# MoE token gather for experts 2 to 7: piecewise indirect DMA and VectorE block transposes in place of TensorE transposes, with a re-ordered hidden dimension in the w13 weights

A Trainium2 kernel in raw Bass, reviewed for correctness before it was run.

## The reference

~~~python
import numpy as np
import jax
import jax.numpy as jnp
def _softmax(x, axis=-1):
    return jax.nn.softmax(x, axis=axis)
def _gelu(x):
    return jax.nn.gelu(x, approximate=True)
def _silu(x):
    return jax.nn.silu(x)
def _sigmoid(x):
    return jax.nn.sigmoid(x)
def _layernorm(x, axis=-1, eps=1e-05):
    m = jnp.mean(x, axis=axis, keepdims=True)
    v = jnp.var(x, axis=axis, keepdims=True)
    return (x - m) / jnp.sqrt(v + eps)
def _scatter_add(tgt, idx, src, axis=0):
    return tgt.at[idx].add(src)
def _segment_sum(src, seg, n):
    return jax.ops.segment_sum(src, seg, n)
kernel_name = 'mk_seq_preln_d1_jaxref_r8_dae108'
def setup_inputs(seed: int=0):
    np.random.seed(seed)
    _w = jnp.asarray
    def _L0_attn_setup():
        import jax, jax.numpy as jnp
        import numpy as np
        HIDDEN = 512
        HEADS = 32
        D_K = HIDDEN // HEADS
        key = jax.random.key(seed)
        ks = jax.random.split(key, 5)
        scale = 1.0 / np.sqrt(HIDDEN)
        x = jax.random.normal(ks[0], (2, 256, HIDDEN), dtype=jnp.float32)
        w_q = jax.random.uniform(ks[1], (HIDDEN, HIDDEN), jnp.float32, -scale, scale)
        w_k = jax.random.uniform(ks[2], (HIDDEN, HIDDEN), jnp.float32, -scale, scale)
        w_v = jax.random.uniform(ks[3], (HIDDEN, HIDDEN), jnp.float32, -scale, scale)
        w_o = jax.random.uniform(ks[4], (HIDDEN, HIDDEN), jnp.float32, -scale, scale)
        return {'x': x, 'w_q': w_q, 'w_k': w_k, 'w_v': w_v, 'w_o': w_o}
    _L0_attn_in = _L0_attn_setup()
    def _L0_ffn_setup():
        import jax, jax.numpy as jnp
        import numpy as np
        H, F, E, K = (512, 800, 8, 2)
        B, S = (1, 64)
        key = jax.random.key(seed)
        k0, k1, k2, k3, k4 = jax.random.split(key, 5)
        x = jax.random.normal(k0, (B, S, H), dtype=jnp.float32)
        gate_w = jax.random.normal(k1, (E, H), dtype=jnp.float32) * 0.02
        w1 = jax.random.normal(k2, (E, F, H), dtype=jnp.float32) * 0.02
        w3 = jax.random.normal(k3, (E, F, H), dtype=jnp.float32) * 0.02
        w2 = jax.random.normal(k4, (E, H, F), dtype=jnp.float32) * 0.02
        return {'x': x, 'gate_w': gate_w, 'w1': w1, 'w2': w2, 'w3': w3}
    _L0_ffn_in = _L0_ffn_setup()
    _d = {'L0_attn_x': _L0_attn_in['x'], 'L0_attn_w_q': _L0_attn_in['w_q'], 'L0_attn_w_k': _L0_attn_in['w_k'], 'L0_attn_w_v': _L0_attn_in['w_v'], 'L0_attn_w_o': _L0_attn_in['w_o'], 'L0_ffn_gate_w': _L0_ffn_in['gate_w'], 'L0_ffn_w1': _L0_ffn_in['w1'], 'L0_ffn_w2': _L0_ffn_in['w2'], 'L0_ffn_w3': _L0_ffn_in['w3']}
    _x0 = _d['L0_attn_x']
    _d['L0_attn_x'] = jax.random.normal(jax.random.fold_in(jax.random.key(seed), 1), (2, 512, 512), dtype=_x0.dtype)
    del _x0
    return _d
def reference(L0_attn_x, L0_attn_w_q, L0_attn_w_k, L0_attn_w_v, L0_attn_w_o, L0_ffn_gate_w, L0_ffn_w1, L0_ffn_w2, L0_ffn_w3):
    def _L0_attn_ref(x, w_q, w_k, w_v, w_o):
        import jax, jax.numpy as jnp
        import numpy as np
        HIDDEN = 512
        HEADS = 32
        D_K = HIDDEN // HEADS
        B, S, _ = x.shape
        def proj(w):
            y = jnp.einsum('bsd,ed->bse', x, w)
            return y.reshape(B, S, HEADS, D_K).transpose(0, 2, 1, 3)
        q, k, v = (proj(w_q), proj(w_k), proj(w_v))
        scores = jnp.einsum('bhqd,bhkd->bhqk', q, k) / jnp.sqrt(jnp.float32(D_K))
        attn = jax.nn.softmax(scores, axis=-1)
        out = jnp.einsum('bhqk,bhkd->bhqd', attn, v)
        out = out.transpose(0, 2, 1, 3).reshape(B, S, HIDDEN)
        return jnp.einsum('bse,oe->bso', out, w_o)
    def _L0_ffn_ref(x, gate_w, w1, w2, w3):
        import jax, jax.numpy as jnp
        import numpy as np
        H, F, E, K = (512, 800, 8, 2)
        B, S = (1, 64)
        b, s, h = x.shape
        xt = x.reshape(-1, h)
        T = xt.shape[0]
        logits = xt @ gate_w.T
        probs = jax.nn.softmax(logits, axis=-1)
        top_vals, top_idx = jax.lax.top_k(probs, K)
        top_vals = top_vals / jnp.sum(top_vals, axis=-1, keepdims=True)
        w_full = jnp.zeros((T, E), dtype=xt.dtype).at[jnp.arange(T)[:, None], top_idx].add(top_vals)
        h1 = jnp.einsum('th,efh->tef', xt, w1)
        h3 = jnp.einsum('th,efh->tef', xt, w3)
        act = jax.nn.silu(h1) * h3
        expert_out = jnp.einsum('tef,ehf->teh', act, w2)
        y = jnp.einsum('te,teh->th', w_full, expert_out)
        return y.reshape(b, s, h)
    x = L0_attn_x
    x = x + _L0_attn_ref(_layernorm(x, axis=-1), L0_attn_w_q, L0_attn_w_k, L0_attn_w_v, L0_attn_w_o)
    x = x + _L0_ffn_ref(_layernorm(x, axis=-1), L0_ffn_gate_w, L0_ffn_w1, L0_ffn_w2, L0_ffn_w3)
    return x
_drawn_inputs = setup_inputs
def setup_inputs(seed=0):
    import zlib
    import numpy as np
    out = dict(_drawn_inputs(seed))
    spreads = {}
    factors = {'L0_attn_w_q': 5.831,
     'L0_attn_w_k': 4.907,
     'L0_attn_w_v': 3.023,
     'L0_attn_w_o': 3.0,
     'L0_ffn_gate_w': 3.956,
     'L0_ffn_w1': 3.502,
     'L0_ffn_w2': 3.421,
     'L0_ffn_w3': 3.413}
    for name, (base, spread) in spreads.items():
        noise = np.random.default_rng([zlib.crc32(name.encode()), seed]).standard_normal(out[name].shape)
        drawn = base * np.exp(spread * noise) if base else spread * noise
        out[name] = jnp.asarray(drawn.astype(out[name].dtype))
    for name, factor in factors.items():
        out[name] = (out[name] * factor).astype(out[name].dtype)
    return out
~~~

## The kernel before

This version passed the check below.

Parts that the change does not touch are left out, as marked.

~~~python
import concourse.bass as bass
from concourse import mybir
from contextlib import ExitStack
P = 128
B, S, HID = 2, 512, 512
NH, D = 32, 16
T = B * S
NT = T // P
TPB = S // P
HC = HID // P
E, F, TOPK = 8, 800, 2
FC = -(-F // P)
FTAIL = F - (FC - 1) * P
STACK = 3 * FTAIL
GH = 4
NG = B * NH // GH
UNITS = 8
PROD = 3
ROWS = PROD * D
HALF = 64
BLOCK = 32
RING = 4
SUBS = 3
CAP_0 = 2 * P
CAP = 302
STEP = 12
CAP_MORE = 2 * P
CAPS = [CAP_0] + [CAP - STEP * n for n in range(E - 1)]
EXTRA = 7
MT = E + EXTRA
THIRDS = sum(c > 2 * P for c in CAPS)
LAST = E - 1
AHEAD = 28
FILL = {57: (0, 0, 2), 58: (0, 2, 3), 59: (0, 3, 4), 60: (1, 0, 1), 61: (1, 1, 2), 62: (1, 2, 3), 63: (1, 3, 4)}
MORE_AT = SUBS * LAST + 2
NSUB = MORE_AT + 2 * EXTRA
UNIT = 2 * HC * P
TUNIT = 2 * HC * FTAIL
NU = FC
LOADS = ((0, 2), (2, 4), (4, NU))
W13 = (FC - 1) * UNIT + TUNIT
PARTS = 3
EPS = 1e-5
def moe_layer(nc: bass.Bass, x, wq, wk, wv, wo, gw, w13, w2, w2t, out):
    f32, f32r, bf16 = mybir.dt.float32, mybir.dt.float32r, mybir.dt.bfloat16
    fp16 = mybir.dt.float16
    i32, u32 = mybir.dt.int32, mybir.dt.uint32
    ALU, ACT, AX = mybir.AluOpType, mybir.ActivationFunctionType, mybir.AxisListType
    xn2_dram = nc.dram_tensor("xn2_rows", [1 + T, HID], f32, kind="Internal").ap()
    ctx = ExitStack()
    with ctx:
        def sem(name):
            return ctx.enter_context(nc.semaphore(name))
        def sb(c, name, shape, dt=f32):
            return c.enter_context(nc.sbuf_tensor(name, shape, dt))
# ... lines 56 to 178 left out
        tokens = sb(ctx, "tokens", [P, TOPK, NT])
        parts = sb(ctx, "parts", [P, PARTS, TOPK, NT], bf16)
        token_of = sb(ctx, "token_of", [P, TOPK, NT, NSUB], fp16)
        weight_of = sb(ctx, "weight_of", [P, TOPK, NT, PARTS, NSUB], bf16)
        w_rest = sb(ctx, "w_rest", [P, 2, TOPK, NT])
        weight_parts = sb(ctx, "weight_parts", [P, PARTS, NSUB])
        inv = sb(ctx, "inv", [P, 2, NSUB])
        empty = sb(ctx, "empty", [P, NSUB])
        from_row = sb(ctx, "from_row", [P, NSUB], u32)
        to_row = sb(ctx, "to_row", [P, NSUB], u32)
        from_now = sb(ctx, "from_now", [P, SUBS], u32)
        to_now = sb(ctx, "to_now", [P, SUBS], u32)
        carrier = sb(ctx, "carrier", [P, SUBS + 1])
        passed = sb(ctx, "passed", [P, E, E])
        tile_f = sb(ctx, "tile_f", [P, MT])
        tile_i = sb(ctx, "tile_i", [P, MT], i32)
        more_i = sb(ctx, "more_i", [P, 1], i32)
        new_f = sb(ctx, "new_f", [P, MT])
        new_i = sb(ctx, "new_i", [P, MT], i32)
        ps4 = ctx.enter_context(nc.psum_tensor("ps4", [P, 4, 512], f32))
        ps2 = ctx.enter_context(nc.psum_tensor("ps2", [P, 2, 512], f32))
        ps_o = ctx.enter_context(nc.psum_tensor("ps_o", [P, 512], f32))
        ps_m = ctx.enter_context(nc.psum_tensor("ps_m", [P, 512], f32))
        banks = [ps4[:, i, :] for i in range(4)] + [ps2[:, i, :] for i in range(2)] + [ps_o[:, :], ps_m[:, :]]
        NB = len(banks)
# ... lines 204 to 247 left out
        s_op, s_res, s_xn2, s_t2, s_t2e, s_lg = (sem(n) for n in ("s_op", "s_res", "s_xn2", "s_t2", "s_t2e", "s_lg"))
        s_lsh, s_lex, s_pick, s_rank, s_slot = (sem(n) for n in ("s_lsh", "s_lex", "s_pick", "s_rank", "s_slot"))
        s_w13 = [sem(f"s_w13_{q}") for q in range(len(LOADS))]
        s_w2 = sem("s_w2")
        s_hi13, s_lo13 = sem("s_hi13"), sem("s_lo13")
        s_hi2 = sem("s_hi2")
        s_lo2 = [sem(f"s_lo2_{h}") for h in range(3)]
        s_xg = [sem(f"s_xg{m}") for m in range(SUBS)]
        s_xt, s_xh, s_xl = (sem(n) for n in ("s_xt", "s_xh", "s_xl"))
        s_ug, s_up, s_silu, s_act = (sem(n) for n in ("s_ug", "s_up", "s_silu", "s_act"))
        s_ah, s_al = (sem(n) for n in ("s_ah", "s_al"))
        s_tail_lo, s_tail_sum = sem("s_tail_lo"), sem("s_tail_sum")
        s_down, s_yt, s_yr, s_ye = (sem(n) for n in ("s_down", "s_yt", "s_yr", "s_ye"))
        s_last = sem("s_last")
        s_add = [sem(f"s_add{m}") for m in range(SUBS)]
        s_now, s_sent = sem("s_now"), sem("s_sent")
        N_CONST = 18
        jobs = []
        for b in range(B):
# ... lines 267 to 286 left out
        def job_read(eng, n):
            if jobs[n][0] in "tqk":
                eng.wait_ge(s_jd, d_count[n])
            eng.wait_ge(s_ja, a_count[n])
        def head_at(g, j, rows):
            at, slot, row = (g // 2) % RING, 2 * (g % 2) + j // 2, HALF * (j % 2)
            return [t[at][row:row + rows, slot, :] for t in (qs, ks)]
# ... lines 294 to 315 left out
        def cap_of(i):
            return CAPS[i] if isinstance(i, int) else CAP_MORE
        def subs_of(i):
            return -(-cap_of(i) // P)
        def rows_of_sub(i, m):
            return min(P, cap_of(i) - m * P)
        def thirds(i):
            return sum(subs_of(n) == SUBS for n in range(i)) if isinstance(i, int) else THIRDS
        def subs_ahead(i):
            return 2 * i + thirds(i)
        def sub_at(i):
            return SUBS * i if isinstance(i, int) else 2 * (i - E) + MORE_AT
        def by_rows(i):
# ... lines 329 to 331 left out
        def downs_done(eng, i):
            if not isinstance(i, int) or i and by_rows(i - 1):
                eng.wait_ge(s_last, 2 * rows_tiles(i))
            elif i:
                eng.wait_ge(s_down, HC * thirds(i))
        def y_bank(i, m):
            return ps2[:, m, :] if by_rows(i) else (ps_o[:, :], ps2[:, 0, :], ps2[:, 1, :])[m]
        def landed(i, m):
            return i if m < 2 else thirds(i)
        def unit_at(u):
            return u * UNIT, UNIT if u < NU - 1 else TUNIT
        def rows_bank(i, m):
            return (ps_m[:, :], ps2[:, 0, :], ps2[:, 1, :])[m] if isinstance(i, int) and i == 0 else (
                ps_m[:, :], ps_o[:, :])[m % 2]
        def max_bank(g, what):
            return max_banks[turn_of[g, what] % 3]
        def max_bank_free(eng, g, what):
            n = turn_of[g, what] - 3
            if n >= 0:
# ... lines 351 to 358 left out
        def _(sp):
# ... lines 360 to 369 left out
            for m in range(SUBS):
                sp.dma_start(out[T + m * P:T + (m + 1) * P, :], rec_row[:, :]).then_inc(s_init, 16)
            sp.dma_start(xn2_dram[0:1, :], rec_row[0:1, :]).then_inc(s_rows, 16)
            def ready(pair):
                if pair != 1:
# ... lines 375 to 481 left out
            for m in range(SUBS):
                sp.wait_ge(s_add[m], 16 * landed(E, m))
        @block.gpsimd
        def _(pool):
            pool.memset(idle_b[:, :], 1.0).then_inc(s_idle, 1)
            pool.memset(ident[:, :], 0.0).then_inc(s_zero, 1)
            pool.memset(before_b[:, :], 1.0).then_inc(s_zero, 1)
            pool.memset(rec_row[:, :], 0.0).then_inc(s_zero, 1)
# ... lines 490 to 511 left out
            pool.iota(key_bias[:, 1:E], pattern=[[-1, E - 1]], base=E - 1, channel_multiplier=0,
                      allow_small_or_imprecise_dtypes=True).then_inc(s_const, 1)
            pool.memset(key_bias[:, 0:1], float(2 * E * T)).then_inc(s_const, 1)
            pool.memset(cap_bias[:, 1:E], float(CAP + STEP)).then_inc(s_const, 1)
            pool.memset(cap_bias[:, 0:1], float(CAP_0)).then_inc(s_const, 1)
            pool.iota(token_parts[:, 0, :, :], pattern=[[0, TOPK], [P, NT]], base=0, channel_multiplier=0,
                      allow_small_or_imprecise_dtypes=True).then_inc(s_const, 1)
# ... lines 519 to 535 left out
            for c in range(NG // 2 - 1):
                pool.wait_ge(s_sh, c + 1)
                for done in s_oc:
                    pool.wait_ge(done, 16 * (c + 1))
                pool.tensor_tensor(o_all[:, c, :], o_all[:, c, :], rec_all[:, :], ALU.mult).then_inc(s_on, 1)
                pool.wait_ge(s_on, c + 1)
                pool.tensor_copy(o_hi[:, c, :], o_all[:, c, :]).then_inc(s_oh, 1)
                pool.wait_ge(s_oh, c + 1)
                pool.tensor_tensor(o_lo[:, c, :], o_all[:, c, :], o_hi[:, c, :].bitcast(f32),
                                   ALU.subtract).then_inc(s_ol, 1)
                if c == 4:
                    pool.wait_ge(s_wo, 16)
                    for n in range(HC):
                        pool.tensor_copy(wo_hi[:, n, :], wo_sb[:, n, :]).then_inc(s_woh, 1)
                    for n in range(HC):
                        pool.wait_ge(s_woh, n + 1)
                        pool.tensor_tensor(wo_lo[:, n, :], wo_sb[:, n, :], wo_hi[:, n, :].bitcast(f32),
                                           ALU.subtract).then_inc(s_wol, 1)
            pool.wait_ge(s_pv, 2 * TPB * NG)
            pool.memset(w2_sb[:, FC - 1, :], 0.0).then_inc(s_tail, 1)
            def gather(at, i):
                for m in range(subs_of(i)):
                    rows = rows_of_sub(i, m)
                    pool.indirect_dma_start(
                        out=xg[0:rows, m, :], out_offset=None, in_=xn2_dram[:, :],
                        in_offset=bass.IndirectOffsetOnAxis(ap=at[0:rows, m:m + 1], axis=0)).then_inc(s_xg[m], 16)
            def rows_in(i, count):
                n = subs_of(i)
                pool.tensor_copy(from_now[:, 0:n], from_row[:, bass.ds(sub_at(i), n)]).then_inc(s_now, 1)
                pool.wait_ge(s_now, count)
                pool.tensor_tensor(carrier[:, SUBS:], dump_1[:, 0:1], dump_1[:, 0:1], ALU.add)
                gather(from_now, i)
            def add_rows(i, count):
                n = subs_of(i)
                pool.tensor_copy(to_now[:, 0:n], to_row[:, bass.ds(sub_at(i), n)]).then_inc(s_now, 1)
                pool.wait_ge(s_now, count)
                for m in range(n):
                    rows = rows_of_sub(i, m)
                    pool.wait_ge(s_ye, subs_ahead(i) + m + 1)
                    pool.tensor_tensor(carrier[:, m:m + 1], dump_1[:, 0:1], dump_1[:, 0:1], ALU.add)
                    pool.indirect_dma_start(
                        out=out[:, :], out_offset=bass.IndirectOffsetOnAxis(ap=to_now[0:rows, m:m + 1], axis=0),
                        in_=y_sb[0:rows, m, :], in_offset=None, compute_op=ALU.add).then_inc(s_add[m], 16)
            def added(i):
                for m in range(SUBS):
# ... lines 581 to 583 left out
            pool.wait_ge(s_where, 1)
            pool.wait_ge(s_rows, 16 * (1 + B))
            gather(from_row_0, 0)
            pool.tensor_tensor(carrier[:, SUBS:], dump_1[:, 0:1], dump_1[:, 0:1], ALU.add).then_inc(s_sent, 1)
            pool.wait_ge(s_where, 2)
            pool.wait_ge(s_xt, subs_ahead(1))
            rows_in(1, 1)
            for i in range(E):
                if i < E - 2:
                    pool.wait_ge(s_xt, subs_ahead(i + 2))
                    rows_in(i + 2, 2 * i + 2)
                if i == 0:
                    pool.wait_ge(s_where, 3)
                    pool.wait_ge(s_init, 16 * (SUBS + 1))
                added(i)
                add_rows(i, 2 * i + 3 if i < E - 2 else E + i)
            n = tiles_taken(pool)
            with pool.Fori(E, MT) as i:
                with pool.If(i < n):
                    rows_in(i, 2 * i)
                    added(i)
                    add_rows(i, 2 * i + 1)
                    added(i + 1)
        @block.tensor
        def _(pe):
            def three(o, x_hi, x_lo, w_hi, w_lo, start, stop):
                pe.matmul(o, x_hi, w_hi, start=start, stop=False)
                pe.matmul(o, x_hi, w_lo, start=False, stop=False)
                return pe.matmul(o, x_lo, w_hi, start=False, stop=stop)
            def pv(g, kc, q0, q1):
                if not 0 <= g < NG:
# ... lines 615 to 735 left out
            for a, b in steps:
# ... lines 737 to 768 left out
                if b in FILL:
                    projection(*FILL[b])
            def turned(t):
                pe.wait_ge(s_xn2, t + 1)
                max_bank_free(pe, t, "router")
# ... lines 774 to 850 left out
                last.then_inc(s_inv, 1)
            def slot_weights():
                for k in range(TOPK):
                    pe.wait_ge(s_heavy, k + 1)
                    for t in range(NT):
                        last = pe.matmul(ps_m[:, 0:PARTS * NSUB], row_hot[:, k, t, :],
                                         weight_of[:, k, t, :, :].rearrange("p a m -> p (a m)"),
                                         start=(k == 0 and t == 0), stop=(k == TOPK - 1 and t == NT - 1))
                last.then_inc(s_invw, 1)
            def rows_in(i, m):
                rows = rows_of_sub(i, m)
                pe.wait_ge(s_xg[m], 16 * (landed(i, m) + 1))
                if not isinstance(i, int):
                    pe.wait_ge(s_ye, subs_ahead(i))
                if not (isinstance(i, int) and i == 0):
                    pe.wait_ge(s_xl, subs_ahead(i) + max(m - 1, 0))
                for c in range(HC):
                    last = pe.transpose(rows_bank(i, m)[:, c * P:c * P + rows], xg[0:rows, m, c * P:(c + 1) * P],
                                        ident[0:rows, 0:rows])
                last.then_inc(s_xt, 1)
            def first_products(cap):
                for w_part, x_part, ready, ready_0 in ((w13_hi, xgT_hi, s_xh, s_xh_0), (w13_lo, xgT_hi, s_xh, s_xh_0),
                                                       (w13_hi, xgT_lo, s_xl, s_xl_0)):
                    pe.wait_ge(ready, 1)
                    pe.wait_ge(ready_0, 1)
                    for c in range(HC):
                        if c == HC // 2:
                            pe.wait_ge(ready, subs_of(0))
                        last = pe.matmul(ps4[:, 0, 0:cap], w_part[:, c * P:(c + 1) * P], x_part[:, c, 0:cap],
                                         start=(w_part is w13_hi and x_part is xgT_hi and c == 0),
                                         stop=(x_part is xgT_lo and c == HC - 1))
                return last
            def up(i):
# ... lines 884 to 886 left out
                if not first:
                    pe.wait_ge(s_xl, subs_ahead(i) + subs_of(i))
                for u in range(NU):
                    if u == 2 and first:
# ... lines 891 to 929 left out
            def down(i, h):
# ... lines 931 to 933 left out
                elif not first:
                    pe.wait_ge(s_ye, subs_ahead(i - 1) + min(h + 2, subs_of(i - 1)))
                cap = cap_of(i)
                for c in range(FC - 1):
                    if h == 0 and c in (0, FC // 2):
                        pe.wait_ge(s_lo2[c // (FC // 2)], i + 1)
                    if h == 0:
                        pe.wait_ge(s_al, NU * i + c + 1)
# ... lines 942 to 952 left out
                          start=False, stop=True).then_inc(s_down, 1)
            def down_rows(i, m):
                n = rows_of_sub(i, m)
                rows = slice(m * P, m * P + n)
                for c in range(FC - 1):
                    if m == 0 and c in (0, FC // 2):
                        pe.wait_ge(s_lo2[c // (FC // 2)], i + 1)
                    if m == 0:
                        pe.wait_ge(s_al, NU * i + c + 1)
                    if m == 1 and c == FC // 2 and isinstance(i, int) and i < LAST and subs_of(i + 1) == SUBS:
                        rows_in(i + 1, 2)
                    three(y_bank(i, m)[0:n, :], act_hi[:, c, rows], act_lo[:, c, rows], w2_hi[:, c, :],
                          w2_lo[:, c, :], c == 0, False)
            def down_rows_tail(i, m):
                n = rows_of_sub(i, m)
                if m == 0:
                    pe.wait_ge(s_al, NU * (i + 1))
                    pe.wait_ge(s_lo2[2], i + 1)
                pe.matmul(y_bank(i, m)[0:n, :], act_hi[0:STACK, FC - 1, m * P:m * P + n], w2_hi[0:STACK, FC - 1, :],
                          start=False, stop=True).then_inc(s_last, 1)
            def step(i):
                up(i)
                follows = isinstance(i, int) and i < LAST
                if by_rows(i):
                    if not (isinstance(i, int) and i == 0):
                        pe.wait_ge(s_ye, subs_ahead(i))
                    if follows:
                        rows_in(i + 1, 0)
                    down_rows(i, 0)
                    if follows:
                        rows_in(i + 1, 1)
                    down_rows_tail(i, 0)
                    down_rows(i, 1)
                    down_rows_tail(i, 1)
                else:
                    for h in range(HC):
                        if h < subs_of(i + 1):
                            rows_in(i + 1, h)
                        down(i, h)
            pe.wait_ge(s_sorted, 1)
            rows_in(0, 0)
            keep_warm(ps4[:, 1, :], 4)
            pe.wait_ge(s_xg[1], 16)
            for half, done in enumerate((s_xt_0, s_xt)):
                for c in range(2):
                    at = slice((2 * half + c) * P, (2 * half + c + 1) * P)
                    last = pe.transpose(ps2[:, half, c * P:(c + 1) * P], xg[:, 1, at], ident[:, :])
                last.then_inc(done, 1)
            keep_warm(ps4[:, 1, :], 6)
            for i in range(E):
                step(i)
            n = tiles_taken(pe)
            with pe.Fori(E, MT) as i:
                with pe.If(i < n):
                    for m in range(2):
                        rows_in(i, m)
                    step(i)
        @block.scalar
        def _(a):
# ... lines 1012 to 1014 left out
            def weights(which):
                a.wait_ge(s_w[which], 16)
                at = slice(P if which == 0 else 0, HID)
                a.activation(w_hi[which][:, :, at], w_raw[which][:, :, at], ACT.Copy).then_inc(s_wh, 1)
            root(1, 0, 2)
            root(2, 2, TPB)
            a.wait_ge(s_wq0, 16)
            a.activation(w_hi[0][:, :, 0:P], w_raw[0][:, :, 0:P], ACT.Copy).then_inc(s_wqh, 1)
            for n, (kind, b, i) in enumerate(jobs[:-1]):
                o = job_bank[n]
# ... lines 1025 to 1030 left out
                if kind == "t":
                    a.activation(xnT_hi[:, :, i * P:(i + 1) * P], o.rearrange("p (c t) -> p c t", c=HC),
                                 ACT.Copy).then_inc(s_ja, 1)
                elif kind == "v":
                    a.activation(v_ones[:, b * TPB + i, :, :, 0], o.rearrange("p (h d) -> p h d", d=D),
                                 ACT.Copy).then_inc(s_ja, 1)
                else:
                    hi = q_hi if kind == "q" else k_hi
                    a.activation(hi[:, b * HC + i, :], o, ACT.Copy).then_inc(s_ja, 1)
            def raw_out(g, q0, q1):
                a.wait_ge(s_pv, 2 * TPB * (g + 1) - (q1 < S))
# ... lines 1042 to 1044 left out
                a.activation(o_raw[:, g % 2, q0:q1], ps_o[:, q0:q1],
                             ACT.Copy).then_inc(s_or, 2 if q1 - q0 == S else 1)
            whole = [b for at, b in steps if at is None]
            for b in range(TPB * (NG + 1)):
# ... lines 1049 to 1051 left out
                if (s, p) == (0, 1):
                    a.wait_ge(s_job, len(jobs))
                    a.activation(v_ones[:, NT - 1, :, :, 0], ps_o.rearrange("p (h d) -> p h d", d=D),
                                 ACT.Copy).then_inc(s_ja, 1)
                for u in (2 * p, 2 * p + 1):
                    if s < NG:
# ... lines 1058 to 1065 left out
                        a.activation(probs_t[:, kc % 2, 2 * half:2 * half + 2, :], ps4[:, 2 * (n % 2):2 * (n % 2) + 2, :],
                                     ACT.Exp, scale=D ** -0.5).then_inc(s_ex, 1)
            def turned(t):
                a.wait_ge(s_t2, t + 1)
                a.activation(xn2T[:, t, :, :], max_bank(t, "router").rearrange("p (c t) -> p c t", c=HC),
                             ACT.Copy).then_inc(s_t2e, 1)
            def parts_out(n, tiles):
                a.wait_ge(s_part, n + 1)
                a.activation(lg_t[:, n, 0:tiles * P], ps4[:, n, 0:tiles * P], ACT.Copy).then_inc(s_partc, 1)
            def split13(i, u):
                first = isinstance(i, int) and i == 0
# ... lines 1077 to 1080 left out
                if u < NU - 1:
                    a.activation(w13_hi[:, at], w13_sb[:, at], ACT.Copy).then_inc(s_hi13, 1)
                else:
                    a.activation(tail_w[:, :, 0, :], w13_sb[:, at].rearrange("p (c n) -> p c n", c=HC),
                                 ACT.Copy).then_inc(s_hi13, 1)
            root(B + 2, 0, 2)
            a.wait_ge(s_on, NG // 2)
            a.activation(o_hi[:, NG // 2 - 1, :], o_all[:, NG // 2 - 1, :], ACT.Copy).then_inc(s_endh, 1)
            root(B + 3, 2, 3)
            turned(0)
# ... lines 1091 to 1106 left out
            def split2(i, h):
                a.wait_ge(s_w2, 32 * (i + 1))
                downs_done(a, i)
                c = slice(FC // 2, FC) if h else slice(0, FC // 2)
                a.activation(w2_hi[:, c, :], w2_sb[:, c, :], ACT.Copy).then_inc(s_hi2, 1)
            def silu(i, u, cap):
                first = isinstance(i, int) and i == 0
# ... lines 1114 to 1122 left out
                if tail:
                    a.activation(tail_lo[:, 0:cap], ps4[2 * FTAIL:P, 2 * (u % 2), 0:cap], ACT.Copy).then_inc(s_tail_lo, 1)
                    a.wait_ge(s_tail_sum, i + 1)
                    a.activation(gate[FTAIL:2 * FTAIL, u % 2, 0:cap], tail_sum[0:FTAIL, 0:cap],
# ... lines 1127 to 1129 left out
            def inner_hi(i, u, cap):
                a.wait_ge(s_act, NU * i + u + 1)
                downs_done(a, i)
                if u < NU - 1:
                    a.activation(act_hi[:, u, 0:cap], act[:, u % 2, 0:cap], ACT.Copy).then_inc(s_ah, 1)
                else:
                    at = slice(FTAIL, 2 * FTAIL)
                    a.activation(act_hi[0:FTAIL, u, 0:cap], act[at, u % 2, 0:cap], ACT.Copy)
                    a.activation(act_hi[at, u, 0:cap], act[at, u % 2, 0:cap], ACT.Copy).then_inc(s_ah, 1)
            def rows_hi(i, m):
                a.wait_ge(s_xt, subs_ahead(i) + m + 1)
                if not (isinstance(i, int) and i == 0):
                    a.wait_ge(s_up, NU * i)
                rows = rows_of_sub(i, m)
                a.activation(xgT_hi[:, :, m * P:m * P + rows],
                             rows_bank(i, m).rearrange("p (c t) -> p c t", c=HC)[:, :, 0:rows],
                             ACT.Copy).then_inc(s_xh, 1)
            def hidden_out(i, h):
                a.wait_ge(s_down, HC * thirds(i) + h + 1)
                if thirds(i) == 0:
                    a.wait_ge(s_init, 16 * (SUBS + 1))
                else:
                    a.wait_ge(s_yr, SUBS * thirds(i))
                cap = cap_of(i)
                a.activation(yT[:, h, 0:cap], ps2[:, h % 2, 0:cap], ACT.Copy).then_inc(s_yt, 1)
            def y_out(i, m):
                if by_rows(i):
                    a.wait_ge(s_last, 2 * rows_tiles(i) + m + 1)
                else:
                    a.wait_ge(s_yr, SUBS * thirds(i) + m + 1)
                a.wait_ge(s_weight, 1)
                free = landed(i, m)
# ... lines 1162 to 1164 left out
                a.activation(y_sb[0:rows, m, :], y_bank(i, m)[0:rows, :], ACT.Copy,
                             scale=inv[0:rows, 1, bass.ds(sub_at(i) + m, 1)]).then_inc(s_ye, 1)
            def step(i):
                cap = cap_of(i)
# ... lines 1169 to 1200 left out
            for half, (ready, done) in enumerate(((s_xt_0, s_xh_0), (s_xt, s_xh))):
                a.wait_ge(ready, half + 1)
                a.activation(xgT_hi[:, 2 * half:2 * half + 2, P:2 * P],
                             ps2[:, half, 0:2 * P].rearrange("p (c t) -> p c t", c=2), ACT.Copy).then_inc(done, 1)
            for i in range(E):
                step(i)
# ... lines 1207 to 1215 left out
        def _(v):
            chain, norms = [0], [0]
            def link(ins):
                chain[0] += 1
                ins.then_inc(s_dve, 1)
                v.wait_ge(s_dve, chain[0])
            def spread(x, t0, t1):
# ... lines 1223 to 1225 left out
            def variance(t0, t1):
                for t in range(t0, t1):
                    ins = v.bn_aggr(aggr[:, t, :], stats[:, t, :])
                link(ins)
                v.tensor_scalar(rstd[:, t0:t1], aggr[:, t0:t1, 1], EPS, None, ALU.add).then_inc(s_var, 1)
            def scaled(to, x, t0, t1, done):
                norms[0] += 1
                v.wait_ge(s_std, norms[0])
                link(v.reciprocal(rstd[:, t0:t1], rstd[:, t0:t1]))
                for t in range(t0, t1):
                    v.tensor_scalar(to[:, t, :], x[:, t, :], aggr[:, t, 0:1], rstd[:, t:t + 1],
                                    ALU.subtract, ALU.mult).then_inc(done, 1)
            def weights(which):
                v.wait_ge(s_wh, which + 1)
# ... lines 1240 to 1395 left out
            v.tensor_tensor(beyond[:, 0, :, :], ps_m[:, 0:NT * E].rearrange("p (t e) -> p t e", e=E),
                            per_expert(cap_e[:, :]), ALU.subtract).then_inc(s_sorted, 1)
            link(v.tensor_tensor(full[:, :, :], over[:, :].unsqueeze(2).broadcast_to([P, E, SUBS]), full_at[:, :, :],
                                 ALU.is_gt))
# ... lines 1400 to 1419 left out
            def experts_of_tiles():
# ... lines 1421 to 1429 left out
                link(v.tensor_tensor(new_f[:, 1:MT], tile_f[:, 1:MT], tile_f[:, 0:MT - 1], ALU.subtract))
                v.tensor_scalar(new_i[:, :], new_f[:, :], 0.0, None, ALU.not_equal).then_inc(s_slot, 1)
            def subs_hot():
                subs = sub_of[:, :].unsqueeze(1).broadcast_to([P, NT, NSUB])
# ... lines 1434 to 1443 left out
            def tables():
                v.wait_ge(s_inv, 1)
                v.tensor_copy(from_row[:, :], ps2[:, 0, 0:NSUB]).then_inc(s_where, 1)
                link(v.tensor_copy(inv[:, 0, :], ps2[:, 0, 0:NSUB]))
                link(v.scalar_tensor_tensor(empty[:, :], inv[:, 0, :], 0.0, dump_1[:, :], ALU.is_equal, ALU.mult))
                v.scalar_tensor_tensor(to_row[:, :], inv[:, 0, :], -1.0, empty[:, :],
                                       ALU.add, ALU.add).then_inc(s_where, 1)
            def token_weights():
                v.wait_ge(s_lex, 1)
# ... lines 1453 to 1460 left out
            def weights_of(k):
                for n in range(PARTS):
                    ins = v.tensor_tensor(weight_of[:, k, :, n, :], sub_hot[:, k, :, :],
                                          parts[:, n, k, :].unsqueeze(2).broadcast_to([P, NT, NSUB]), ALU.mult)
                ins.then_inc(s_heavy, 1)
            def weights_in():
                v.wait_ge(s_invw, 1)
                link(v.tensor_copy(weight_parts[:, :, :].rearrange("p a m -> p (a m)"), ps_m[:, 0:PARTS * NSUB]))
                link(v.tensor_tensor(inv[:, 1, :], weight_parts[:, 0, :], weight_parts[:, 1, :], ALU.add))
                v.tensor_tensor(inv[:, 1, :], inv[:, 1, :], weight_parts[:, 2, :], ALU.add).then_inc(s_weight, 1)
            def split2(i, h):
                v.wait_ge(s_hi2, 2 * i + h + 1)
                downs_done(v, i)
                c = slice(FC // 2, FC - 1) if h else slice(0, FC // 2)
                v.tensor_tensor(w2_lo[:, c, :], w2_sb[:, c, :], w2_hi[:, c, :].bitcast(f32),
                                ALU.subtract).then_inc(s_lo2[h], 1)
                if h:
                    at = slice(FTAIL, 2 * FTAIL)
                    v.tensor_tensor(w2_hi[at, FC - 1, :], w2_sb[at, FC - 1, :], w2_hi[at, FC - 1, :].bitcast(f32),
                                    ALU.subtract).then_inc(s_lo2[2], 1)
            def rows_lo(i, m):
                v.wait_ge(s_xh, subs_ahead(i) + m + 1)
                if not (isinstance(i, int) and i == 0):
                    v.wait_ge(s_up, NU * i)
                rows = rows_of_sub(i, m)
                at = slice(m * P, m * P + rows)
                v.tensor_tensor(xgT_lo[:, :, at], rows_bank(i, m).rearrange("p (c t) -> p c t", c=HC)[:, :, 0:rows],
                                xgT_hi[:, :, at].bitcast(f32), ALU.subtract).then_inc(s_xl, 1)
            def gated(i, u, cap):
                if u == NU - 1:
                    v.wait_ge(s_tail_lo, i + 1)
                    v.tensor_tensor(tail_sum[:, 0:cap], ps4[0:2 * FTAIL, 2 * (u % 2), 0:cap], tail_lo[:, 0:cap],
                                    ALU.add).then_inc(s_tail_sum, 1)
                v.wait_ge(s_silu, NU * i + u + 1)
                v.wait_ge(s_up, NU * i + u + 1)
                if u >= 2:
                    v.wait_ge(s_al, NU * i + u - 1)
# ... lines 1498 to 1500 left out
                if u < NU - 1:
                    v.tensor_tensor(act[:, u % 2, 0:cap], gate[:, u % 2, 0:cap], ps4[:, pair + 1, 0:cap],
                                    ALU.mult).then_inc(s_act, 1)
                else:
                    at = slice(FTAIL, 2 * FTAIL)
                    v.tensor_tensor(act[at, u % 2, 0:cap], gate[at, u % 2, 0:cap], tail_sum[at, 0:cap],
                                    ALU.mult).then_inc(s_act, 1)
            def inner_lo(i, u, cap):
                v.wait_ge(s_ah, NU * i + u + 1)
                downs_done(v, i)
                if u < NU - 1:
                    v.tensor_tensor(act_lo[:, u, 0:cap], act[:, u % 2, 0:cap], act_hi[:, u, 0:cap].bitcast(f32),
                                    ALU.subtract).then_inc(s_al, 1)
                else:
                    at = slice(FTAIL, 2 * FTAIL)
                    v.tensor_tensor(act_hi[2 * FTAIL:STACK, u, 0:cap], act[at, u % 2, 0:cap], act_hi[at, u, 0:cap].bitcast(f32),
                                    ALU.subtract).then_inc(s_al, 1)
            def step(i):
                opening, second = (isinstance(i, int) and i == n for n in range(2))
# ... lines 1520 to 1533 left out
                        weights_of(0)
                    if second and u == 1:
                        weights_of(1)
                    if second and u == 2:
                        weights_in()
                    if u in (3, 4):
                        split2(i, u - 3)
                    if u == NU - 2:
                        inner_lo(i, u, cap)
                inner_lo(i, NU - 1, cap)
                if isinstance(i, int) and i < LAST:
                    for m in range(SUBS):
                        if m < subs_of(i + 1):
                            rows_lo(i + 1, m)
                        for u in (((0, 1), (2, 3), (4, 5, 6)) if i else ((0, 1), (2,), (3, 4, 5, 6)))[m]:
                            split13(i + 1, u)
            v.wait_ge(s_sent, 1)
            subs_hot()
            rows_lo(0, 0)
            for half, (ready, done) in enumerate(((s_xh_0, s_xl_0), (s_xh, s_xl))):
                v.wait_ge(ready, half + 1)
                at = xgT_lo[:, 2 * half:2 * half + 2, P:2 * P]
                v.tensor_tensor(at, ps2[:, half, 0:2 * P].rearrange("p (c t) -> p c t", c=2),
                                xgT_hi[:, 2 * half:2 * half + 2, P:2 * P].bitcast(f32), ALU.subtract).then_inc(done, 1)
            split13(0, 1)
            tokens_of(0)
# ... lines 1560 to 1571 left out
def kernel(L0_attn_x, L0_attn_w_q, L0_attn_w_k, L0_attn_w_v, L0_attn_w_o,
           L0_ffn_gate_w, L0_ffn_w1, L0_ffn_w2, L0_ffn_w3):
    import numpy as np
    import concourse.bacc as bacc
    from concourse.bass_utils import run_bass_kernel_spmd
    def rows_first(w_t):
        r, n = w_t.shape
        return np.ascontiguousarray(w_t.reshape(r // P, P, n).transpose(1, 0, 2).reshape(P, -1))
    order = np.array([(8 * c + 4 * half + 2 * p + par) * D + d for c in range(HC)
                      for par in range(2) for d in range(D) for half in range(2) for p in range(2)])
    w1, w2, w3 = (np.asarray(w) for w in (L0_ffn_w1, L0_ffn_w2, L0_ffn_w3))
    main = (FC - 1) * P
    gate_w, up_w = (w.transpose(0, 2, 1).reshape(E, HC, P, F).transpose(0, 2, 1, 3) for w in (w1, w3))
    pairs = np.stack([w[..., :main].reshape(E, P, HC, FC - 1, P).transpose(0, 1, 3, 2, 4) for w in (gate_w, up_w)], axis=3)
    tails = np.concatenate([w[..., main:] for w in (gate_w, up_w)], axis=3)
    w13 = np.ascontiguousarray(np.concatenate([pairs.reshape(E, P, -1), tails.reshape(E, P, -1)], axis=2))
    w2_t = w2.transpose(0, 2, 1)
    w2_main = np.ascontiguousarray(
        w2_t[:, :main, :].reshape(E, FC - 1, P, HID).transpose(0, 2, 1, 3).reshape(E, P, -1))
    arrays = {
        "x": np.asarray(L0_attn_x).reshape(T, HID),
        "wq": rows_first(np.asarray(L0_attn_w_q).T[:, order]),
# ... lines 1594 to 1602 left out
    args = [nc.dram_tensor(k, a.shape, mybir.dt.from_np(a.dtype), kind="ExternalInput").ap() for k, a in arrays.items()]
    args.append(nc.dram_tensor("out", (T + SUBS * P, HID), mybir.dt.float32, kind="ExternalOutput").ap())
# ... lines 1605 to 1608 left out
~~~

## The change

The change takes the activation transposes of experts 2 to 7 off TensorE. GpSimd gathers each routed row as four 128-float pieces, placed so that one VectorE 32×32 block transpose per sub-tile, done in place in `xg`, leaves the hidden dimension on partitions. ScalarE and VectorE then split `xg` directly into the hi and lo operands. Hidden index `4p + c` replaces `c*128 + p`, so the host layout of `w13` and the remaining TensorE transposes (experts 0 and 1, overflow tiles) follow the new order.

~~~diff
--- before.py
+++ after.py
@@ -33,8 +33,10 @@
 AHEAD = 28
 FILL = {57: (0, 0, 2), 58: (0, 2, 3), 59: (0, 3, 4), 60: (1, 0, 1), 61: (1, 1, 2), 62: (1, 2, 3), 63: (1, 3, 4)}
 MORE_AT = SUBS * LAST + 2
 NSUB = MORE_AT + 2 * EXTRA
+PIECED = 2
+PIECED_AT = SUBS * PIECED
 UNIT = 2 * HC * P
 TUNIT = 2 * HC * FTAIL
 NU = FC
 LOADS = ((0, 2), (2, 4), (4, NU))
@@ -184,8 +186,9 @@
         weight_parts = sb(ctx, "weight_parts", [P, PARTS, NSUB])
         inv = sb(ctx, "inv", [P, 2, NSUB])
         empty = sb(ctx, "empty", [P, NSUB])
         from_row = sb(ctx, "from_row", [P, NSUB], u32)
+        from_piece = sb(ctx, "from_piece", [P, MORE_AT - PIECED_AT, P // BLOCK], u32)
         to_row = sb(ctx, "to_row", [P, NSUB], u32)
         from_now = sb(ctx, "from_now", [P, SUBS], u32)
         to_now = sb(ctx, "to_now", [P, SUBS], u32)
         carrier = sb(ctx, "carrier", [P, SUBS + 1])
@@ -253,8 +256,10 @@
         s_hi2 = sem("s_hi2")
         s_lo2 = [sem(f"s_lo2_{h}") for h in range(3)]
         s_xg = [sem(f"s_xg{m}") for m in range(SUBS)]
         s_xt, s_xh, s_xl = (sem(n) for n in ("s_xt", "s_xh", "s_xl"))
+        s_piece = [sem(f"s_piece{m}") for m in range(SUBS)]
+        s_from, s_xd = sem("s_from"), sem("s_xd")
         s_ug, s_up, s_silu, s_act = (sem(n) for n in ("s_ug", "s_up", "s_silu", "s_act"))
         s_ah, s_al = (sem(n) for n in ("s_ah", "s_al"))
         s_tail_lo, s_tail_sum = sem("s_tail_lo"), sem("s_tail_sum")
         s_down, s_yt, s_yr, s_ye = (sem(n) for n in ("s_down", "s_yt", "s_yr", "s_ye"))
@@ -337,8 +342,26 @@
         def y_bank(i, m):
             return ps2[:, m, :] if by_rows(i) else (ps_o[:, :], ps2[:, 0, :], ps2[:, 1, :])[m]
         def landed(i, m):
             return i if m < 2 else thirds(i)
+        def pieced(i):
+            return isinstance(i, int) and i >= PIECED
+        def blocks_of(i, m):
+            return -(-rows_of_sub(i, m) // BLOCK)
+        def pieces_ahead(i, m):
+            return sum(blocks_of(n, m) for n in range(PIECED, i) if m < subs_of(n))
+        def subs_pieced(i):
+            return subs_ahead(i) - subs_ahead(PIECED)
+        def subs_turned(i):
+            return subs_ahead(i) if isinstance(i, int) else subs_ahead(i) - subs_pieced(E)
+        def whole_rows(i, m):
+            return landed(i, m) if isinstance(i, int) else i - (E - PIECED)
+        def turned_rows(i, m):
+            if pieced(i):
+                turned = xg[:, m, :].rearrange("p (t c) -> p c t", c=HC)
+            else:
+                turned = rows_bank(i, m).rearrange("p (c t) -> p c t", c=HC)
+            return turned[:, :, 0:rows_of_sub(i, m)]
         def unit_at(u):
             return u * UNIT, UNIT if u < NU - 1 else TUNIT
         def rows_bank(i, m):
             return (ps_m[:, :], ps2[:, 0, :], ps2[:, 1, :])[m] if isinstance(i, int) and i == 0 else (
@@ -564,8 +587,17 @@
                 pool.tensor_copy(from_now[:, 0:n], from_row[:, bass.ds(sub_at(i), n)]).then_inc(s_now, 1)
                 pool.wait_ge(s_now, count)
                 pool.tensor_tensor(carrier[:, SUBS:], dump_1[:, 0:1], dump_1[:, 0:1], ALU.add)
                 gather(from_now, i)
+            def pieces_in(i):
+                pool.tensor_tensor(carrier[:, SUBS:], dump_1[:, 0:1], dump_1[:, 0:1], ALU.add)
+                for m in range(subs_of(i)):
+                    for g in range(blocks_of(i, m)):
+                        at = sub_at(i) + m - PIECED_AT
+                        pool.indirect_dma_start(
+                            out=xg[:, m, g * P:(g + 1) * P], out_offset=None,
+                            in_=xn2_dram[:, :].rearrange("r (a k) -> (r a) k", a=P // BLOCK),
+                            in_offset=bass.IndirectOffsetOnAxis(ap=from_piece[:, at, g:g + 1], axis=0)).then_inc(s_piece[m], 16)
             def add_rows(i, count):
                 n = subs_of(i)
                 pool.tensor_copy(to_now[:, 0:n], to_row[:, bass.ds(sub_at(i), n)]).then_inc(s_now, 1)
                 pool.wait_ge(s_now, count)
@@ -589,21 +621,25 @@
             pool.wait_ge(s_xt, subs_ahead(1))
             rows_in(1, 1)
             for i in range(E):
                 if i < E - 2:
-                    pool.wait_ge(s_xt, subs_ahead(i + 2))
-                    rows_in(i + 2, 2 * i + 2)
+                    if i == 0:
+                        pool.wait_ge(s_from, 1)
+                        pool.wait_ge(s_xt, subs_ahead(2))
+                    else:
+                        pool.wait_ge(s_xl, subs_ahead(i + 2))
+                    pieces_in(i + 2)
                 if i == 0:
                     pool.wait_ge(s_where, 3)
                     pool.wait_ge(s_init, 16 * (SUBS + 1))
                 added(i)
-                add_rows(i, 2 * i + 3 if i < E - 2 else E + i)
+                add_rows(i, i + 2)
             n = tiles_taken(pool)
             with pool.Fori(E, MT) as i:
                 with pool.If(i < n):
-                    rows_in(i, 2 * i)
+                    rows_in(i, 2 * i - (E - 2))
                     added(i)
-                    add_rows(i, 2 * i + 1)
+                    add_rows(i, 2 * i - (E - 3))
                     added(i + 1)
         @block.tensor
         def _(pe):
             def three(o, x_hi, x_lo, w_hi, w_lo, start, stop):
@@ -856,18 +892,19 @@
                         last = pe.matmul(ps_m[:, 0:PARTS * NSUB], row_hot[:, k, t, :],
                                          weight_of[:, k, t, :, :].rearrange("p a m -> p (a m)"),
                                          start=(k == 0 and t == 0), stop=(k == TOPK - 1 and t == NT - 1))
                 last.then_inc(s_invw, 1)
+            def chunk_in(m, rows, c):
+                return xg[0:rows, m, :].rearrange("r (p c) -> r c p", c=HC)[:, c, :]
             def rows_in(i, m):
                 rows = rows_of_sub(i, m)
-                pe.wait_ge(s_xg[m], 16 * (landed(i, m) + 1))
+                pe.wait_ge(s_xg[m], 16 * (whole_rows(i, m) + 1))
                 if not isinstance(i, int):
                     pe.wait_ge(s_ye, subs_ahead(i))
                 if not (isinstance(i, int) and i == 0):
                     pe.wait_ge(s_xl, subs_ahead(i) + max(m - 1, 0))
                 for c in range(HC):
-                    last = pe.transpose(rows_bank(i, m)[:, c * P:c * P + rows], xg[0:rows, m, c * P:(c + 1) * P],
-                                        ident[0:rows, 0:rows])
+                    last = pe.transpose(rows_bank(i, m)[:, c * P:c * P + rows], chunk_in(m, rows, c), ident[0:rows, 0:rows])
                 last.then_inc(s_xt, 1)
             def first_products(cap):
                 for w_part, x_part, ready, ready_0 in ((w13_hi, xgT_hi, s_xh, s_xh_0), (w13_lo, xgT_hi, s_xh, s_xh_0),
                                                        (w13_hi, xgT_lo, s_xl, s_xl_0)):
@@ -958,9 +995,9 @@
                     if m == 0 and c in (0, FC // 2):
                         pe.wait_ge(s_lo2[c // (FC // 2)], i + 1)
                     if m == 0:
                         pe.wait_ge(s_al, NU * i + c + 1)
-                    if m == 1 and c == FC // 2 and isinstance(i, int) and i < LAST and subs_of(i + 1) == SUBS:
+                    if m == 1 and c == FC // 2 and isinstance(i, int) and i == 0:
                         rows_in(i + 1, 2)
                     three(y_bank(i, m)[0:n, :], act_hi[:, c, rows], act_lo[:, c, rows], w2_hi[:, c, :],
                           w2_lo[:, c, :], c == 0, False)
             def down_rows_tail(i, m):
@@ -971,9 +1008,9 @@
                 pe.matmul(y_bank(i, m)[0:n, :], act_hi[0:STACK, FC - 1, m * P:m * P + n], w2_hi[0:STACK, FC - 1, :],
                           start=False, stop=True).then_inc(s_last, 1)
             def step(i):
                 up(i)
-                follows = isinstance(i, int) and i < LAST
+                follows = isinstance(i, int) and i + 1 < PIECED
                 if by_rows(i):
                     if not (isinstance(i, int) and i == 0):
                         pe.wait_ge(s_ye, subs_ahead(i))
                     if follows:
@@ -985,19 +1022,16 @@
                     down_rows(i, 1)
                     down_rows_tail(i, 1)
                 else:
                     for h in range(HC):
-                        if h < subs_of(i + 1):
-                            rows_in(i + 1, h)
                         down(i, h)
             pe.wait_ge(s_sorted, 1)
             rows_in(0, 0)
             keep_warm(ps4[:, 1, :], 4)
             pe.wait_ge(s_xg[1], 16)
             for half, done in enumerate((s_xt_0, s_xt)):
                 for c in range(2):
-                    at = slice((2 * half + c) * P, (2 * half + c + 1) * P)
-                    last = pe.transpose(ps2[:, half, c * P:(c + 1) * P], xg[:, 1, at], ident[:, :])
+                    last = pe.transpose(ps2[:, half, c * P:(c + 1) * P], chunk_in(1, P, 2 * half + c), ident[:, :])
                 last.then_inc(done, 1)
             keep_warm(ps4[:, 1, :], 6)
             for i in range(E):
                 step(i)
@@ -1136,15 +1170,16 @@
                     at = slice(FTAIL, 2 * FTAIL)
                     a.activation(act_hi[0:FTAIL, u, 0:cap], act[at, u % 2, 0:cap], ACT.Copy)
                     a.activation(act_hi[at, u, 0:cap], act[at, u % 2, 0:cap], ACT.Copy).then_inc(s_ah, 1)
             def rows_hi(i, m):
-                a.wait_ge(s_xt, subs_ahead(i) + m + 1)
+                if pieced(i):
+                    a.wait_ge(s_xd, subs_pieced(i) + m + 1)
+                else:
+                    a.wait_ge(s_xt, subs_turned(i) + m + 1)
                 if not (isinstance(i, int) and i == 0):
                     a.wait_ge(s_up, NU * i)
                 rows = rows_of_sub(i, m)
-                a.activation(xgT_hi[:, :, m * P:m * P + rows],
-                             rows_bank(i, m).rearrange("p (c t) -> p c t", c=HC)[:, :, 0:rows],
-                             ACT.Copy).then_inc(s_xh, 1)
+                a.activation(xgT_hi[:, :, m * P:m * P + rows], turned_rows(i, m), ACT.Copy).then_inc(s_xh, 1)
             def hidden_out(i, h):
                 a.wait_ge(s_down, HC * thirds(i) + h + 1)
                 if thirds(i) == 0:
                     a.wait_ge(s_init, 16 * (SUBS + 1))
@@ -1483,10 +1518,23 @@
                 if not (isinstance(i, int) and i == 0):
                     v.wait_ge(s_up, NU * i)
                 rows = rows_of_sub(i, m)
                 at = slice(m * P, m * P + rows)
-                v.tensor_tensor(xgT_lo[:, :, at], rows_bank(i, m).rearrange("p (c t) -> p c t", c=HC)[:, :, 0:rows],
-                                xgT_hi[:, :, at].bitcast(f32), ALU.subtract).then_inc(s_xl, 1)
+                v.tensor_tensor(xgT_lo[:, :, at], turned_rows(i, m), xgT_hi[:, :, at].bitcast(f32),
+                                ALU.subtract).then_inc(s_xl, 1)
+            def pieces_from():
+                for a in range(P // BLOCK):
+                    for g in range(P // BLOCK):
+                        ins = v.tensor_scalar(from_piece[BLOCK * a:BLOCK * (a + 1), :, g],
+                                              inv[BLOCK * g:BLOCK * (g + 1), 0, PIECED_AT:MORE_AT],
+                                              float(P // BLOCK), float(a), ALU.mult, ALU.add)
+                ins.then_inc(s_from, 1)
+            def pieces_turned(i):
+                for m in range(subs_of(i)):
+                    n = blocks_of(i, m)
+                    v.wait_ge(s_piece[m], 16 * (pieces_ahead(i, m) + n))
+                    blocks = xg[:, m, 0:n * P].rearrange("p (g k c) -> p g c k", k=BLOCK, c=HC)
+                    v.transpose(blocks, blocks).then_inc(s_xd, 1)
             def gated(i, u, cap):
                 if u == NU - 1:
                     v.wait_ge(s_tail_lo, i + 1)
                     v.tensor_tensor(tail_sum[:, 0:cap], ps4[0:2 * FTAIL, 2 * (u % 2), 0:cap], tail_lo[:, 0:cap],
@@ -1539,8 +1587,12 @@
                     if u in (3, 4):
                         split2(i, u - 3)
                     if u == NU - 2:
                         inner_lo(i, u, cap)
+                        if opening:
+                            pieces_from()
+                        elif isinstance(i, int) and i < LAST:
+                            pieces_turned(i + 1)
                 inner_lo(i, NU - 1, cap)
                 if isinstance(i, int) and i < LAST:
                     for m in range(SUBS):
                         if m < subs_of(i + 1):
@@ -1580,9 +1632,9 @@
     order = np.array([(8 * c + 4 * half + 2 * p + par) * D + d for c in range(HC)
                       for par in range(2) for d in range(D) for half in range(2) for p in range(2)])
     w1, w2, w3 = (np.asarray(w) for w in (L0_ffn_w1, L0_ffn_w2, L0_ffn_w3))
     main = (FC - 1) * P
-    gate_w, up_w = (w.transpose(0, 2, 1).reshape(E, HC, P, F).transpose(0, 2, 1, 3) for w in (w1, w3))
+    gate_w, up_w = (w.transpose(0, 2, 1).reshape(E, P, HC, F) for w in (w1, w3))
     pairs = np.stack([w[..., :main].reshape(E, P, HC, FC - 1, P).transpose(0, 1, 3, 2, 4) for w in (gate_w, up_w)], axis=3)
     tails = np.concatenate([w[..., main:] for w in (gate_w, up_w)], axis=3)
     w13 = np.ascontiguousarray(np.concatenate([pairs.reshape(E, P, -1), tails.reshape(E, P, -1)], axis=2))
     w2_t = w2.transpose(0, 2, 1)
~~~

## The check

The check is the build for the chip, then a run in the instruction-level simulator with its race detector on. The run must end, and the outputs must be finite and agree with the reference within bounds. The ways it can end:

A. it passes
B. a data race: two accesses to the same memory (SBUF, PSUM or DRAM) that nothing orders, a PSUM bank conflict among them
C. a semaphore race: a wait that different increments can meet, or an increment or clear that is not ordered with a wait and can change what the wait sees
D. deadlock or hang: instructions wait on each other for ever, whether the build finds the cycle, the simulator stops, or the run times out
E. NaN or inf turns up in an output or on the way
F. wrong values: finite, but they differ from the reference by more than the check allows
G. a read of memory that was never written or still holds another tile's data, or an access out of bounds
H. the build refuses the kernel: no space, an operand or instruction that the hardware rules do not allow, or a check of the builder such as low-precision accumulation
I. the chip stops the program with an error

## The review, before the run

**Layout.** `pieces_from` stores `4*inv + a`, with `inv` taken from slot `32g+j`, at partition `32a+j`. The DMA therefore puts X[row(32g+j), 128a+x] at `xg[32a+j, m, 128g+x]`. The view `"p (g k c) -> p g c k"` makes x = 4k+c. The Trainium skill's VectorE page says the transpose works on independent 32×32 blocks, so partition 32a+k, column 4(32g+j)+c receives X[row, 4(32a+k)+c]. `turned_rows` reads `(t c) -> c t`, which is hidden index 4p+c. `chunk_in` gives 4p+c on the TensorE path, and `reshape(E, P, HC, F)` gives the same order in the weights. All three agree.

**Indices.** CAPS is 256, 302, 290, 278, 266, 254, 242, 230, so subs are 2,3,3,3,3,2,2,2. `at` runs from 0 to 16 in a 17-wide table. The largest piece is 4·1024+3 = 4099, below 4100. Empty slots use zero row 0. Third subs take 2, 1 and 1 blocks. The transpose reads only the `n*P` columns that were written, and 34, 22 and 10 rows need 136, 88 and 40 of them.

**Counts.**
- `subs_ahead` is 0,2,5,8,11,14,16,18, then 20 at E.
- `s_piece[0]` and `s_piece[1]` gain 64 per expert; `s_piece[2]` reaches 32, 48, 64. VectorE waits for exactly the total issued so far. The next expert's pieces are not issued until `s_xl` shows this expert consumed, so no later DMA can satisfy an earlier wait.
- `s_xt` ends at 5 after expert 1; `subs_turned(8)` = 20−15 = 5.
- `whole_rows(8)` = 2, so the wait is 48 after gathers 0, 1 and 8.
- `s_now`: 1, then `add_rows` 2 to 9, then 10 and 11 for tile 8.
- `s_xd` starts at 0 for expert 2, matching `subs_pieced`.

**Reuse of `xg`.**
- `pieces_in(2)` waits for `s_xt` 5, so expert 1's TensorE reads are over.
- Later pieces wait for `s_xl` at `subs_ahead(i+2)`. `rows_lo` itself waits for `s_xh`, so both ScalarE and VectorE reads are covered.
- The overflow gather follows `s_ye` 20, which depends on expert 7's products and hence on its `s_xl`.
- `from_piece` is written once, before `s_from`. Its `inv` source is written through `link`.

**PSUM after `rows_in` is removed.** `ps_o` is rewritten by expert i's returned rows. `down(i, 0)` first waits for `subs_ahead(i-1) + 2` of `s_ye`, so the previous `y_out` read is finished. `ps2` keeps its `s_ye` waits in `down` and in the row steps. Expert 1 has such a wait in `down` at h<2, too. So nothing is lost there.

**Deadlock.** Pool trip i waits for `rows_lo(i+1)`, at the end of VectorE `step(i)`, before `add_rows(i)`. VectorE `step(i)` needs the pieces issued in pool trip i−1, which needs `y_out(i-2)`. That output belongs to ScalarE `step(i-1)` at the latest. `y_out(i)` needs `add_rows(i-1)`, also earlier. The chain always points backwards. It assumes ScalarE's hidden `step` issues `inner_hi(i, 5)` before `rows_hi(i+1, 0)`, which is the natural order because `rows_hi` already waits for all of expert i's `s_up`.

**Instruction forms.** `pieces_from` uses 32-partition operands at quadrant starts, a single tensor input, and exact integers in fp32. The new `rows_lo` has both SBUF inputs at partition 0. The transpose is fp32, in place, with three free dimensions. The stride-4 TensorE input is an ordinary access pattern. `from_piece` costs 272 bytes per partition.

**Least trusted.** The rearranged `in_` of the indirect DMA needs the index scaled by the view's 128-element row, not by the tensor's 512. After that come the unseen position of `tables()` in the opening step (it must precede u = 5) and the hidden ScalarE order. `tables()` must run early because expert 1's gather waits on `s_where` 2.

A 74%, B 5%, C 2%, D 6%, E 1%, F 4%, G 3%, H 4%, I 1%.

Forecast: A.

## The result

The version failed with a data race.

~~~text
RaceCondition: Single-core race (core 0)
WRITE(carrier) without proper synchronization with prior op WRITE(carrier) which is Pool instruction #69, but this WRITE is only synchronized with Pool instructions through #68.
Prior Instruction I-1168 :  PL TensorTensor wait:S[s_now]>=1 out=[dt.float32@carrier_set+3:[[4, 128], [1, 1]]] in=[dt.float32@dump_1_set:[[37, 128], [1, 1]], dt.float32@dump_1_set:[[37, 128], [1, 1]]] op=AluOpType.add 
Current Instruction I-1180 :  PL TensorTensor wait:S[s_xt]>=5 out=[dt.float32@carrier_set+3:[[4, 128], [1, 1]]] in=[dt.float32@dump_1_set:[[37, 128], [1, 1]], dt.float32@dump_1_set:[[37, 128], [1, 1]]] op=AluOpType.add 
~~~

## Why

**The fault.** `pieces_in` begins with the same dummy write as `rows_in`:

`pool.tensor_tensor(carrier[:, SUBS:], dump_1[:, 0:1], dump_1[:, 0:1], ALU.add)`

Both write column 3 of `carrier`, which is the tool's `carrier_set+3`. `rows_in` has two lines in front of that write which `pieces_in` lacks: `pool.tensor_copy(from_now[:, 0:n], from_row[:, bass.ds(sub_at(i), n)]).then_inc(s_now, 1)` and `pool.wait_ge(s_now, count)`. They bring in indices, and they also order Pool after itself. The copy comes after the previous `carrier` write on Pool, so waiting for the copy covers that write.

**Order of events.**
- `rows_in(1, 1)` copies `from_now`, waits for `s_now` ≥ 1, and writes `carrier` column 3. That is the prior instruction, I-1168, Pool #69, which carries `wait:S[s_now]>=1`. It has no `then_inc`. The awaited copy precedes it, which fits "only synchronized with Pool instructions through #68" in the message.
- Three gathers follow, since expert 1 has 302 rows.
- Trip `i = 0` of the expert loop waits for `s_from` and then for `s_xt` at `subs_ahead(2)`, which is 5. It then calls `pieces_in(2)`, whose first instruction is the current one, I-1180, with `wait:S[s_xt]>=5`.

Neither wait reaches #69. `s_xt` counts TensorE transposes of rows that the gather DMAs brought in, and `s_from` comes from VectorE. Both can trace back to work Pool issued, but no visible path starts at the completion of #69.

In the version before, the same place held `rows_in(2, 2)`. Its copy came after #69, and the wait for `s_now` ≥ 2 stood before the next write to column 3. Dropping the handshake removed that edge.

**Only one trip is exposed.** For `i` ≥ 1 the previous write to column 3 is the one in `pieces_in(i + 1)`, from trip `i - 1`. Between the two stands `add_rows(i - 1, i + 1)`, with its own copy and `pool.wait_ge(s_now, count)`. The `rows_in` of the overflow loop has its own handshake. The first `carrier` write, in front of `rows_in(1, 1)`, is covered by the wait for `s_now` ≥ 1.

**A small repair (not run).** No repair is shown. One candidate is to give `pieces_in` its own column: allocate `carrier` with `SUBS + 2` columns, let `pieces_in` write `carrier[:, SUBS + 1:]`, and narrow the two other `carrier[:, SUBS:]` uses to `carrier[:, SUBS:SUBS + 1]`. The two writes then touch different bytes, so the conflict is gone rather than hidden. Writes to the new column in successive trips stay ordered by the `s_now` wait in `add_rows`. Columns 0 to 2 would not do, because `add_rows` writes them and the next `pieces_in` follows with no `s_now` wait between. A semaphore increment on the `carrier` write in `rows_in(1, 1)`, awaited before `pieces_in(2)`, would also restore the edge (not run).

The layout, the weight order, the piece indices and the VectorE transposes have nothing to do with this message.

**Not settled.** The run stopped at this race, so it says nothing about later races or about the values. What the dummy write is needed for is not shown either; the message only shows that it holds the wait.

## On a chip

Probably only the checker objects. The Trainium skill's GPSIMD page says each Q7 core serves its own 16 partitions of every instruction and starts the next one after finishing its share, so both writes to a given partition come from one core in order. Both also add the same `dump_1` column to itself, and no printed line reads `carrier`; no chip run is shown.

## The review in hindsight

The review forecast A and gave B 5%. It never names `carrier`, although `pieces_in` contains a new write to it.

What is missing belongs beside the count "`s_now`: 1, then `add_rows` 2 to 9, then 10 and 11 for tile 8." The values are right, but the review shows them only as counts against waits. That the missing increments had also ordered Pool's writes after Pool's own earlier ones was not considered. The reuse section lists `xg` and `from_piece`, the data buffers, and leaves out the scratch tile.

The printed code was enough. Setting `pieces_in` beside `rows_in` shows the same `carrier[:, SUBS:]` write without the copy and wait in front of it. Asking what orders that write in trip 0 after the one in `rows_in(1, 1)` leaves only `s_from` and `s_xt`, and neither is incremented by a Pool compute instruction after that write.

The checks of layout, counts and `xg` reuse are not contradicted by the message, but the run did not confirm them either.

## What to carry to other kernels

When a change drops a copy with its semaphore handshake, list every buffer whose accesses that wait ordered, including dummy or scratch tiles that nothing reads. The race detector can flag two unordered writes to the same bytes even on one engine. A wait on another engine's later work does not by itself cover an instruction that carries no increment; here it did not, although DMAs that fed that work were issued after the instruction. Check the first trip separately, since a later call in the loop body may supply the edge for all the others.
